# A change to a kernel

A Trainium2 kernel in raw Bass. Each change is traced through the code before it is run; then its result is given, and at the end why.

## The inputs

From the reference program:

~~~python
kernel_name = 'mk_prb_d1_jaxref_r8_77c25b'
~~~

The reference program's inputs, by name, type and shape:

~~~text
L0_attn_source: float32 [32, 256, 128]
L0_attn_Wq: float32 [16, 128, 64]
L0_attn_bq: float32 [16, 64]
L0_attn_Wk: float32 [16, 128, 64]
L0_attn_bk: float32 [16, 64]
L0_attn_Wv: float32 [16, 128, 64]
L0_attn_bv: float32 [16, 64]
L0_attn_Wc: float32 [1024, 128]
L0_attn_bc: float32 [128]
L0_ffn_gate_w: float32 [8, 128]
L0_ffn_gate_b: float32 [8]
L0_ffn_w1: float32 [8, 256, 128]
L0_ffn_b1: float32 [8, 256]
L0_ffn_w3: float32 [8, 256, 128]
L0_ffn_b3: float32 [8, 256]
L0_ffn_w2: float32 [8, 128, 128]
L0_ffn_b2: float32 [8, 128]
L0_ffn_sw1: float32 [256, 128]
L0_ffn_sb1: float32 [256]
L0_ffn_sw3: float32 [256, 128]
L0_ffn_sb3: float32 [256]
L0_ffn_sw2: float32 [128, 128]
L0_ffn_sb2: float32 [128]
~~~

## The kernel

This version passes the check below. Parts that the changes do not touch are left out, as marked.

~~~python
from contextlib import ExitStack
import numpy as np
import concourse.bass as bass
from concourse import mybir
ALU = mybir.AluOpType
ACT = mybir.ActivationFunctionType
AX = mybir.AxisListType
F32 = mybir.dt.float32
F32R = mybir.dt.float32r
I32 = mybir.dt.int32
U32 = mybir.dt.uint32
P = 128
H, DK = 16, 64
PAIRS = H // 2
STEPS = PAIRS
E = 8
NE = E + 1
# ... lines 18 to 25 left out
R_PER_SEQ = STEPS - 2
def is_int(v):
    return isinstance(v, int)
def units_before(b):
    if is_int(b) and b <= FIRST_R:
        return 2 * b
    if is_int(b) and b > END_R:
        return 2 * FIRST_R + STEPS * (END_R - FIRST_R) + 2 * (b - END_R)
    return STEPS * b - (STEPS - 2) * FIRST_R
# ... lines 35 to 52 left out
class Unit:
    def __init__(self, b, s, end):
        if s < 0:
            b, s = b - 1, s + STEPS
        routing = not is_int(b) or FIRST_R <= b < END_R
        there = not is_int(b) or 0 <= b < end
        self.shared = there and s < 2
        self.routed = there and s >= 2 and routing
        self.there = self.shared or self.routed
        self.tt, self.j, self.b = s, s - 2, b
        self.q = s % 2
        if self.there:
            self.n = units_before(b) + s
        if self.routed:
            self.r = R_PER_SEQ * (b - FIRST_R) + self.j
def build(nc, source, Wq, bq, Wk, bk, Wv, bv, Wc, bc, gate_w, gate_b, w1, b1, w3, b3, w2, b2,
          sw1, sb1, sw3, sb3, sw2, sb2, out):
    B, L, D = source.shape
    assert D == P and L == 2 * P
    KT = L // P
    TILES = B * KT
# ... lines 74 to 78 left out
    SCALE = float(DK) ** -0.5
    QCOLS = [L - P * kt for kt in range(KT)]
    QOFF = [sum(QCOLS[:kt]) for kt in range(KT)]
    SW = sum(QCOLS)
    HALF_SEQS = B // HALVES
# ... lines 84 to 87 left out
    STATS_PARTS = [slice(0, 2 * GROUP * STATS_FIRST), slice(2 * GROUP * STATS_FIRST, TILES)]
# ... lines 89 to 92 left out
    xnT_dram = nc.dram_tensor("xnT_dram", (B, P, 2 * L), F32).ap()
    xn_dram = nc.dram_tensor("xn_dram", (TOKENS + P, P), F32).ap()
    sum_dram = nc.dram_tensor("sum_dram", (TOKENS + P, P), F32).ap()
    bias_dram = nc.dram_tensor("bias_dram", (NE, 2, 2 * P), F32).ap()
    slots_dram = [nc.dram_tensor(f"slots_dram{h}", (P * RT, 2), I32).ap() for h in range(HALVES)]
    ctx = ExitStack()
    with ctx:
        def sb(name, shape, dt=F32):
            return ctx.enter_context(nc.sbuf_tensor(name, shape, dt))
# ... lines 102 to 105 left out
        ident = sb("ident", [P, P])
        mask = sb("mask", [P, L])
        ones2 = sb("ones2", [P, P], F32R)
        before_f = sb("before_f", [P, P])
        before = sb("before", [P, P], F32R)
        ones = sb("ones", [P, P], F32R)
        zeros = sb("zeros", [P, P])
        wqkv = [sb(f"wqkv{part}", [P, 3, H * DK], F32R) for part in range(2)]
        w13 = [sb(f"w13{part}", [P, NE * 4 * P], F32R) for part in range(2)]
        w2T = sb("w2T", [P, NE * P])
        wc = sb("wc", [P, PAIRS, P])
        gateT = [sb(f"gateT{part}", [P, E], F32R) for part in range(2)]
        b13 = sb("b13", [P, NE * 4 * P])
        b2r = sb("b2r", [P, NE * P], F32R)
        bv_bb = sb("bv_bb", [P, H * DK])
        bqk = sb("bqk", [P, 2, PAIRS])
        gate_bb = sb("gate_bb", [P, E])
# ... lines 123 to 130 stand in the diff
        moments = sb("moments", [P, TILES, 2])
        rstd = sb("rstd", [P, TILES])
        xg = sb("xg", [P, 2, GROUP, P])
        xnT = [sb(f"xnT{part}", [P, 2, GROUP * P], F32R) for part in range(2)]
        logits = sb("logits", [P, TILES, E])
        first_key = sb("first_key", [P, E])
        restart = sb("restart", [P, E, HT])
        tile_no = sb("tile_no", [P, RT])
        token_no = sb("token_no", [P, TILES], I32)
        score = sb("score", [P, HT, E])
# ... lines 141 to 149 left out
        per_e_i = sb("per_e_i", [P, E], I32)
        end_cmp = raw[:, 3, 0:RT * E].rearrange("p (j e) -> p j e", e=E)
        slot_i = [sb(f"slot_i{k}", [P, HT], I32) for k in range(3)]
        slot_f = [sb(f"slot_f{k}", [P, HT]) for k in range(2)]
        pairs = sb("pairs", [P, HALVES, 2, HT, 2], I32)
        slot_row = sb("slot_row", [P, HALVES, 2, HT], U32)
        tile_e = sb("tile_e", [P, RT])
        tile_expert = sb("tile_expert", [P, HALVES * RT], I32)
        slots = sb("slots", [P, HALVES * RT, 2], I32)
        xT = [sb(f"xT{par}", [P, 2, L], F32R) for par in range(2)]
# ... lines 160 to 171 stand in the diff
        xuT = [sb(f"xuT{part}", [P, 2, P], F32R) for part in range(2)]
        hb = sb("hb", [P, 4 * P])
        hgl = sb("hgl", [P, 2, 2 * P])
        gmin = sb("gmin", [P, 2, P])
        lclip = sb("lclip", [P, 2, P])
        th = sb("th", [P, 2, P])
        tg = sb("tg", [P, 2, P])
# ... lines 179 to 184 stand in the diff
        zeroed = sem("zeroed")
        zeroed_dve = sem("zeroed_dve")
        consts = sem("consts")
        bias_raw_in = sem("bias_raw_in")
        bias_hi = sem("bias_hi")
        bias_lo = sem("bias_lo")
        bias_in = sem("bias_in")
        bias_ordered = sem("bias_ordered")
        bias_in_dram = sem("bias_in_dram")
        b13_in = [sem(f"b13_in_{name}") for name in ("shared", "routed")]
# ... lines 195 to 236 left out
        rdenom_done = sem("rdenom_done")
        v_proj = sem("v_proj")
        v_biased = sem("v_biased")
        v_scaled = sem("v_scaled")
        av_done = sem("av_done")
        heads_ready = sem("heads_ready")
# ... lines 243 to 247 left out
        xuT_done = sem("xuT_done")
        xuT_hi = sem("xuT_hi")
        xuT_lo = sem("xuT_lo")
# ... lines 251 to 257 left out
        a_ready = sem("a_ready")
        aT_done = sem("aT_done")
        aT_ready = sem("aT_ready")
# ... lines 261 to 266 left out
        def unit(b, s):
            return Unit(b, s, B)
        def group_at(b, s, late):
            if not is_int(b):
                return None
            k = STEPS * b + s - late
            g = k // 2 + 1
            return g if k >= 0 and k % 2 == 0 and g < GROUPS else None
        def half_at(b, s, late):
            if not is_int(b):
                return None
            for h in range(HALVES):
                if STEPS * b + s == 2 * (GROUPS // HALVES * (h + 1) - 2) + 3 + late:
# ... lines 280 to 285 left out
        def stats_at(b, s):
            k = STEPS * b + s if is_int(b) else 0
            return STATS_FIRST + k // 2 if k % 2 and k // 2 < GROUPS // 2 - STATS_FIRST else None
        w13_steps = (3, 4, 6, 11, 12, 14, 19, 20)
        def w13_at(b, s):
            return w13_steps.index(STEPS * b + s) if is_int(b) and STEPS * b + s in w13_steps else None
# ... lines 292 to 294 left out
        def normalise(eng, g):
            eng.wait_ge(rstd_done, 2 if g < 2 * STATS_FIRST else 4)
            eng.wait_ge(xg_in[g % 2], 16 * (g // 2 + 1))
            for t in range(GROUP):
                n = g * GROUP + t
                ins = eng.tensor_scalar(xg[:, g % 2, t, :], xg[:, g % 2, t, :], moments[:, n, 0:1], rstd[:, n:n + 1],
                                        ALU.subtract, ALU.mult)
            ins.then_inc(xn_done[g > 0], 1)
        block = ctx.enter_context(nc.Block())
        def main_loop(eng, sequence):
            for i in range(B // 2):
# ... lines 306 to 308 left out
        def _(sp):
# ... lines 310 to 312 left out
            raw13, raw2 = bias13_raw, bias2[0]
            for w, (routed, shared) in enumerate(((b1, sb1), (b3, sb3))):
                sp.dma_start(raw13[w * NE:w * NE + E, :], routed).then_inc(bias_raw_in, 16)
                sp.dma_start(raw13[w * NE + E:w * NE + NE, :], shared.rearrange("(a f) -> a f", a=1)).then_inc(bias_raw_in, 16)
            sp.dma_start(raw2[0:E, :], b2).then_inc(bias_raw_in, 16)
            sp.dma_start(raw2[E:NE, :], sb2.rearrange("(a f) -> a f", a=1)).then_inc(bias_raw_in, 16)
            for i, w in enumerate((Wq, Wk, Wv)):
                sp.dma_start(raw[:, i, :].rearrange("p (h k) -> p h k", h=H), w.rearrange("h d k -> d h k")).then_inc(raw_qkv_in, 16)
            def load_w13(e):
                for w, (routed, shared) in enumerate(((w1, sw1), (w3, sw3))):
                    src = routed[e] if e < E else shared
# ... lines 324 to 330 left out
            sp.dma_start(gate_bb[:, :], gate_b.rearrange("(a e) -> a e", a=1).to_broadcast([P, E])).then_inc(small_in, 16)
            for k, bias in enumerate((bc, sb2)):
                sp.dma_start(out_bias[:, k, :], bias.rearrange("(a e) -> a e", a=1).to_broadcast([P, P])).then_inc(small_in, 16)
            sp.dma_start(bv_bb[:, :], bv.rearrange("h k -> (h k)").rearrange("(a n) -> a n", a=1).to_broadcast([P, H * DK])).then_inc(small_in, 16)
            load_x(1)
            sp.wait_ge(bias_ordered, 1)
            for w in range(2):
                sp.dma_start(bias_dram[:, w, :], bias13[w * NE:(w + 1) * NE, :]).then_inc(bias_in_dram, 16)
            def spread_bias(e0, e1):
                src = bias_dram[e0:e1].rearrange("e w f -> (e w f)").rearrange("(a n) -> a n", a=1)
                sp.dma_start(b13[:, e0 * 4 * P:e1 * 4 * P], src.to_broadcast([P, (e1 - e0) * 4 * P])).then_inc(b13_in[e0 == 0], 16)
# ... lines 342 to 344 left out
            for part, row in enumerate((0, 32)):
                sp.dma_start(b2r[row:row + 1, :].bitcast(F32).rearrange("p (e d) -> p e d", e=NE), bias2[1 + part][:, :].bitcast(F32)).then_inc(bias_in, 16)
            sp.wait_ge(bias_in_dram, 32)
            spread_bias(E, NE)
# ... lines 349 to 354 left out
            def store_xnT(g):
                sp.wait_ge(xnT_lo, g + 1)
                for part in range(2):
                    n = GROUP // KT
                    dst = xnT_dram[g * n:(g + 1) * n].rearrange("s p (a l) -> p s a l", a=2)[:, :, part]
                    sp.dma_start(dst, xnT[part][:, g % 2].bitcast(F32).rearrange("p (s l) -> p s l", l=L)).then_inc(xnT_stored[g % 2], 16)
# ... lines 361 to 363 left out
            def copy_out(lo, hi):
                def rows(t):
                    return t[lo:hi].rearrange("(a r) d -> a (r d)", a=P)
                sp.dma_start(rows(out_rows), rows(sum_dram)).then_inc(out_stored, 16)
# ... lines 368 to 381 left out
            for b in range(FIRST_R):
                for s in range(STEPS):
# ... lines 384 to 393 left out
                    if STEPS * b + s in range(6, 10):
                        init_sum(STEPS * b + s - 6)
                    if STEPS * b + s == 16:
# ... lines 397 to 404 left out
                sp.wait_ge(v_proj, PAIRS // 2 * (b + 1))
                g = (b + 2) // (GROUP // KT)
                sp.wait_ge(xnT_stored[g % 2], 32 * (g // 2 + 1))
                load_seq(b + 2, b % 2)
            def reload(i0, i1):
                with sp.Fori(i0, i1) as i:
                    for par in range(2):
                        sp.wait_ge(v_proj, PAIRS // 2 * (2 * i + par + 1))
# ... lines 413 to 422 left out
            reload(done_in // 2 + 1, B // 2 - 1)
            sp.wait_ge(added, 16 * (add_index_of_seq(END_R - 1) + 1))
            copy_out(TOKENS // HALVES, END_R * L)
            sp.wait_ge(added, 16 * (add_index_of_seq(B - 1) + 1))
            copy_out(END_R * L, TOKENS)
            sp.wait_ge(out_stored, 48)
        @block.gpsimd
        def _(pool):
            pool.memset(b2r[:, :].bitcast(F32), 0.0).then_inc(zeroed, 1)
            pool.memset(ident[:, :], 0.0).then_inc(zeroed, 1)
# ... lines 433 to 435 left out
            pool.affine_select(out=ident[:, :], in_=ident[:, :], compare_op=ALU.not_equal, fill=1.0, base=0,
# ... lines 437 to 462 left out
            def gather(u):
# ... lines 464 to 470 left out
                if not is_int(u.r) or u.r >= 2:
                    pool.wait_ge(xuT_done, u.r - 1)
# ... lines 473 to 475 left out
                pool.indirect_dma_start(out=xu[:, u.j % 2, :], out_offset=None, in_=xn_dram[:, :],
# ... lines 477 to 483 left out
            def add_tile(u):
# ... lines 485 to 487 left out
                pool.indirect_dma_start(out=sum_dram[:, :], out_offset=bass.IndirectOffsetOnAxis(ap=slot[:, u.j, 0:1].bitcast(U32), axis=0),
                                        in_=yu[:, u.q, :], in_offset=None, compute_op=ALU.add).then_inc(added, 16)
            def add_seq(b, par):
                pool.wait_ge(y_ready, b + 1)
                apart(pool)
                before_add(add_index_of_seq(b))
                pool.dma_start(sum_dram[bass.ds(b * L, L)].rearrange("(t p) d -> p t d", p=P), yout[par][:, :, :],
                               accum_op=ALU.add).then_inc(added, 16)
            def sequence(i, par):
                b = 2 * i + par
                for s in range(STEPS):
# ... lines 499 to 506 stand in the diff
                        add_tile(u)
                    if s == 3 and not (is_int(b) and b == 0):
                        add_seq(b - 1, 1 - par)
                    for part in range(2 * SCATTER_STEPS):
                        h = half_at(b, s, SCATTERS_LATE + part)
                        if h is not None:
                            scatter_slots(h, part, STEPS * (FIRST_R - b) - s + part)
            main_loop(pool, sequence)
            add_seq(B - 1, 1)
        @block.scalar
        def _(act):
# ... lines 518 to 521 left out
            def split_w13(e, bank):
                act.wait_ge(wT_done, 1 if e == E else e + 2)
                for w in range(2):
                    ins = act.activation(w13[0][:, (4 * e + 2 * w) * P:(4 * e + 2 * w + 2) * P].rearrange("p (two j) -> p two j", two=2),
                                         bank[:, 2 * P * w:2 * P * (w + 1)].rearrange("p (j two) -> p two j", two=2), ACT.Copy)
                ins.then_inc(wT_hi, 1)
            def halve_w2(e, n, bank, k):
                act.wait_ge(w2T_done, k)
                act.activation(w2T[:, e * P:(e + n) * P], bank[:, 0:n * P], ACT.Copy, scale=0.5).then_inc(w2T_ready, 1)
            def take_root(part):
                act.wait_ge(moments_done, part + 1)
                cols = STATS_PARTS[part]
                act.activation(rstd[:, cols], rstd[:, cols], ACT.Sqrt).then_inc(std_done, 1)
# ... lines 535 to 538 left out
            for i in range(3):
                act.activation(wqkv[0][:, i, :], raw[:, i, :], ACT.Copy).then_inc(qkv_hi, 1)
            split_w13(E, p_s[0])
            halve_w2(E, 1, p_h, 1)
            act.activation(gateT[0][:, :], p_h[:, P:P + E], ACT.Copy).then_inc(gate_hi, 1)
            def split_xnT(g):
                act.wait_ge(xnT_done, g + 1)
                if g >= 2:
                    act.wait_ge(xnT_stored[g % 2], 32 * (g // 2))
                act.activation(xnT[0][:, g % 2, :], p_t[:, :], ACT.Copy).then_inc(xnT_hi, 1)
            def copy_logits(g):
                act.wait_ge(gate_done, g + 1)
                act.activation(logits[:, g * GROUP:(g + 1) * GROUP, :].rearrange("p t e -> p (t e)"), p_t[:, 0:GROUP * E],
                               ACT.Copy).then_inc(logits_ready, 1)
            def qk_evac(b, p):
                act.wait_ge(qk_proj, PAIRS * b + p + 1)
                for j in range(2):
# ... lines 556 to 569 stand in the diff
                if not (is_int(b) and b == 0 and p < 2):
                    act.wait_ge(wc_done, PAIRS * b + p - 1)
# ... lines 572 to 578 stand in the diff
            def evac_aT(u):
                act.wait_ge(aT_done, u.n + 1)
                act.activation(aT[:, u.q, :], p_t[:, P:2 * P], ACT.Copy).then_inc(aT_ready, 1)
            def weigh(u):
                act.wait_ge(yu_done, u.r + 1)
                if not is_int(u.r) or u.r >= 2:
                    b, j = (u.b, u.j - 2) if u.j >= 2 else (u.b - 1, u.j + R_PER_SEQ - 2)
                    act.wait_ge(added, 16 * (add_index_of_tile(b, j) + 1))
                act.activation(yu[:, u.q, :], p_t[:, 2 * P:3 * P], ACT.Copy, scale=weight_of_slot[:, u.j, :]).then_inc(yu_ready, 1)
            def sequence(i, par):
                b = 2 * i + par
                for s in range(STEPS):
                    if s + 1 < PAIRS:
# ... lines 592 to 605 stand in the diff
                        halve_w2(4 * w2_at(b, s), 4, p_h, w2_at(b, s) + 2)
                    exps(b, s, 1)
                    if unit(b, s).there:
                        tanh(unit(b, s))
                    if unit(b, s - 2).routed:
                        weigh(unit(b, s - 2))
                    g = group_at(b, s, 1)
                    if g is not None:
                        split_xnT(g)
                    g = group_at(b, s, 2)
# ... lines 616 to 623 left out
                    if h is not None:
                        act.wait_ge(gate_sub, h + 1)
                        act.activation(score[:, :, :], score[:, :, :], ACT.Exp).then_inc(gate_exp, 1)
            split_xnT(0)
            act.wait_ge(xnT_hi, 1)
            for par in range(2):
                act.activation(xT[par][:, 0, :], xnT[0][:, 0, par * L:(par + 1) * L].bitcast(F32), ACT.Copy).then_inc(first_xT, 1)
# ... lines 631 to 634 left out
            heads_evac(B - 1, PAIRS - 2)
            heads_evac(B - 1, PAIRS - 1)
        @block.tensor
        def _(pe):
# ... lines 639 to 642 left out
            def turn_w13(e, bank):
# ... lines 644 to 646 left out
                for w in range(2):
                    for u in range(2):
                        ins = pe.transpose(bank[:, (2 * w + u) * P:(2 * w + u + 1) * P], w13_raw(e)[:, w, u, :], ident[:, :])
                ins.then_inc(wT_done, 1)
            def turn_w2(k):
                pe.wait_ge(raw_w2_in, 16)
                for e in range(4):
                    ins = pe.transpose(p_h[:, e * P:(e + 1) * P], w2_raw[:, 4 * k + e, :], ident[:, :])
# ... lines 655 to 658 left out
            pe.transpose(p_h[:, 0:P], sw2_raw, ident[:, :])
            pe.transpose(p_h[:, P:P + E], gate_raw, ident[0:E, 0:E]).then_inc(w2T_done, 1)
            def wait_turned(b, s):
                if STEPS * b + s >= 1:
                    pe.wait_ge(aT_ready, units_before(b) + min(s, 2))
            def turn_xn(g, b, s):
# ... lines 665 to 668 left out
                for t in range(GROUP):
                    ins = pe.transpose(p_t[:, t * P:(t + 1) * P], xg[:, g % 2, t, :], ident[:, :])
                ins.then_inc(xnT_done, 1)
            def gate(g, b, s):
                pe.wait_ge(xnT_lo, g + 1)
                wait_turned(b, s)
                for t in range(GROUP):
                    cols = slice(t * P, (t + 1) * P)
                    ins = three(p_t[:, t * E:(t + 1) * E], [xnT[k][:, g % 2, cols] for k in range(2)],
                                [gateT[k][:, :] for k in range(2)], start=True, stop=True, skip_group_check=True)
                ins.then_inc(gate_done, 1)
            def count_tokens(h, b):
                pe.wait_ge(h_biased, units_before(b + 1))
                pe.wait_ge(wT_lo, NE)
                pe.wait_ge(rt, RT_STEPS * h + RT_CHOSEN)
                m = chosen[:, :, :].rearrange("p t e -> p (t e)")
                pe.matmul(p_h[:, 0:HT * E], before[:, :], m, start=True, stop=True, skip_group_check=True)
# ... lines 686 to 693 stand in the diff
                if u.tt == 0 and is_int(u.b) and 0 < u.b <= 3:
                    pe.wait_ge(wT_lo, sum(k < STEPS * u.b for k in w13_steps) + 1)
                for h in range(HALVES):
                    if u.tt == 0 and is_int(u.b) and h in [half_at(u.b - 1, s, 6) for s in range(2, STEPS)]:
                        pe.wait_ge(rt, RT_STEPS * h + RT_COUNTED)
                if u.shared:
                    stat = [xT[par][:, k, u.tt * P:(u.tt + 1) * P] for k in range(2)]
                    w = [w[:, E * 4 * P:] for w in w13]
                else:
                    pe.wait_ge(xuT_lo, u.r + 1)
                    stat = [xuT[k][:, u.q, :] for k in range(2)]
                    at = bass.ds(expert[u.j] * (4 * P), 4 * P)
                    w = [w[:, at] for w in w13]
                three(p_h[:, :], stat, w, start=True, stop=True).then_inc(h_done, 1)
            def unit_turn(u, b, s):
                pe.wait_ge(a_ready, u.n + 1)
                g = group_at(b, s, 2)
                if g is not None:
                    pe.wait_ge(xnT_lo, g + 1)
                g = group_at(b, s, 3)
                if g is not None:
# ... lines 715 to 726 stand in the diff
                else:
                    at = bass.ds(expert[u.j] * P, P)
                    dst = p_t[:, 2 * P:3 * P]
                    pe.matmul(dst, aT[:, u.q, :], w2T[:, at], start=True, stop=False, skip_group_check=True)
                    pe.matmul(dst, ones2[:, :], b2r[:, at], start=False, stop=True, skip_group_check=True).then_inc(yu_done, 1)
            def project_qk(b, p, par):
                if p == 0:
                    if is_int(b) and b < 2:
                        pe.wait_ge(first_xT, 4)
                    else:
                        pe.wait_ge(xT_in[par], 16 * ((b - par) // 2) if is_int(b) else 8 * (b - par))
                if not (is_int(b) and b == 0 and p == 0):
                    pe.wait_ge(qk_ready, PAIRS * b + p)
                for j in range(2):
                    ins = three(p_qk[:, j * L:(j + 1) * L], [w[:, j, p * P:(p + 1) * P] for w in wqkv],
                                [xT[par][:, k, :] for k in range(2)], start=True, stop=True)
                ins.then_inc(qk_proj, 1)
            def scores(b, p):
                pe.wait_ge(qk_ready, PAIRS * b + p + 1)
                if not (is_int(b) and b == 0 and p == 0):
                    pe.wait_ge(masked, 2 * (PAIRS * b + p))
                for kt in range(KT):
                    for hh in range(2):
                        rows = slice(DK * hh, DK * (hh + 1))
                        ins = pe.matmul(p_s[hh][:, QOFF[kt]:QOFF[kt] + QCOLS[kt]],
                                        qk[rows, p % 2, 1, kt * P:(kt + 1) * P], qk[rows, p % 2, 0, kt * P:L],
                                        start=True, stop=True, skip_group_check=True)
                        if kt == KT - 1:
                            ins.then_inc(scores_done, 1)
            def project_v(b, g, par):
                if not (is_int(b) and b == 0 and g == 0):
                    pe.wait_ge(v_biased, PAIRS // 2 * b + g)
                cols = slice(g * 2 * P, (g + 1) * 2 * P)
                for kt in range(KT):
                    dst = p_v[:, kt * 2 * P:(kt + 1) * 2 * P]
# ... lines 762 to 778 stand in the diff
                pe.wait_ge(heads_ready, PAIRS * b + p + 1)
                if p == 0 and not (is_int(b) and b == 0):
                    pe.wait_ge(y_ready, b)
                for tt in range(KT):
                    ins = pe.matmul(p_acc[:, tt * P:(tt + 1) * P], headsT[:, p % 2, tt * P:(tt + 1) * P], wc[:, p, :],
                                    start=(p == 0 and tt == 0), stop=False, skip_group_check=True)
                ins.then_inc(wc_done, 1)
            def pair_before(b, s, late):
                if s >= late:
                    return b, s - late
                return None if is_int(b) and b == 0 else (b - 1, s - late + PAIRS)
# ... lines 790 to 792 left out
            def sequence(i, par):
                b = 2 * i + par
                r0 = R_PER_SEQ * (b - FIRST_R)
                for s in range(STEPS):
                    scores(b, s)
                    h = half_at(b, s, 6)
                    if h is not None:
                        count_tokens(h, b)
                    u, out_u, nxt = unit(b, s), unit(b, s - 2), unit(b, s + 1)
                    if s + 1 == STEPS or not nxt.routed:
                        nxt = None
                    if u.routed:
                        if is_int(u.r) and u.r % RT == 0:
                            pe.wait_ge(rt, RT_STEPS * (u.r // RT + 1))
# ... lines 807 to 812 stand in the diff
                        pe.wait_ge(h_biased, units_before(b + 1))
                        turn_w2(w2_at(b, s))
                    if w13_at(b, s) is not None:
                        pe.wait_ge(w2T_ready, min(b, 1) + 2)
                        turn_w13(w13_at(b, s), p_h)
                    if s + 2 < PAIRS:
# ... lines 819 to 828 stand in the diff
                        project_v(b + 1, 0, 1 - par)
                    if pair_before(b, s, 2):
# ... lines 831 to 838 stand in the diff
                    g = group_at(b, s, 2)
                    if g is not None:
                        gate(g, b, s)
            turn_xn(0, 0, 0)
            pe.wait_ge(weights_ready, 2)
            project_qk(0, 0, 0)
            project_v(0, 0, 0)
            project_qk(0, 1, 0)
            pe.wait_ge(weights_ready, 3)
            gate(0, 0, 0)
# ... lines 849 to 856 stand in the diff
            dve.memset(zeros[:, :], 0.0).then_inc(zeroed_dve, 1)
            dve.memset(ones2[:, :].bitcast(F32), 0.0).then_inc(zeroed_dve, 1)
            dve.wait_ge(zeroed_dve, 2)
            for row in (0, 32):
                dve.memset(ones2[row:row + 1, :].bitcast(F32), 1.0)
            dve.memset(ones[:, :].bitcast(F32), 1.0)
            for e in range(E):
                dve.memset(first_key[:, e:e + 1], float(E - e))
            dve.memset(restart[:, :, 1:], 1.0)
            dve.memset(restart[:, :, 0:1], 0.0).then_inc(weights_ready, 1)
            dve.wait_ge(bias_raw_in, 16 * 6)
            dve.tensor_copy(bias13[:, :].rearrange("p (two j) -> p two j", two=2),
                            bias13_raw[:, :].rearrange("p (j two) -> p two j", two=2)).then_inc(bias_ordered, 1)
            dve.tensor_copy(bias2[1][:, :], bias2[0][:, :]).then_inc(bias_hi, 1)
            dve.wait_ge(bias_hi, 1)
            dve.tensor_tensor(bias2[2][:, :], bias2[0][:, :], bias2[1][:, :].bitcast(F32), ALU.subtract).then_inc(bias_lo, 1)
            dve.wait_ge(consts, 3)
            dve.tensor_copy(before[:, :], before_f[:, :])
# ... lines 875 to 883 left out
            def add_eps(part):
                dve.wait_ge(rstd_done, 2 * part + 1)
                cols = STATS_PARTS[part]
                dve.tensor_scalar(rstd[:, cols], moments[:, cols, 1], EPS, None, ALU.add).then_inc(moments_done, 1)
            def invert_std(part):
                dve.wait_ge(std_done, part + 1)
                cols = STATS_PARTS[part]
                dve.reciprocal(rstd[:, cols], rstd[:, cols]).then_inc(rstd_done, 1)
                dve.wait_ge(rstd_done, 2 * part + 2)
            def split_w13(e, bank):
                dve.wait_ge(wT_hi, 1 if e == E else e + 2)
                for w in range(2):
                    def halves(t):
                        return t[:, (4 * e + 2 * w) * P:(4 * e + 2 * w + 2) * P].rearrange("p (two j) -> p two j", two=2)
                    ins = dve.tensor_tensor(halves(w13[1]), bank[:, 2 * P * w:2 * P * (w + 1)].rearrange("p (j two) -> p two j", two=2),
                                            halves(w13[0]).bitcast(F32), ALU.subtract)
# ... lines 900 to 906 left out
            for i in range(3):
                dve.wait_ge(qkv_hi, i + 1)
                ins = dve.tensor_tensor(wqkv[1][:, i, :], raw[:, i, :], wqkv[0][:, i, :].bitcast(F32), ALU.subtract)
            ins.then_inc(weights_ready, 1)
            def split_xnT(g):
# ... lines 912 to 914 left out
                dve.tensor_tensor(xnT[1][:, g % 2, :], p_t[:, :], xnT[0][:, g % 2, :].bitcast(F32), ALU.subtract).then_inc(xnT_lo, 1)
# ... lines 916 to 920 left out
            def over_experts(t):
                return t[:, :].unsqueeze(2).to_broadcast([P, HT, E])
            def subtract_max(h):
# ... lines 924 to 926 left out
                dve.tensor_tensor(score[:, :, :], lg, over_experts(red[0]), ALU.subtract).then_inc(gate_sub, 1)
            def gate_softmax(h):
# ... lines 929 to 931 left out
                then(dve.reciprocal(red[1][:, :], red[0][:, :]))
                then(dve.tensor_tensor(score[:, :, :], score[:, :, :], over_experts(red[1]), ALU.mult))
                then(dve.tensor_tensor(ranked[:, :, :], score[:, :, :], gate_bb[:, :].unsqueeze(1).to_broadcast([P, HT, E]), ALU.add))
            def choose(h, c):
                keys = first_key[:, :].unsqueeze(1).to_broadcast([P, HT, E])
                then(dve.tensor_reduce(red[0][:, :], ranked[:, :, :], AX.X, ALU.max))
                then(dve.tensor_tensor(scratch[:, :, :], ranked[:, :, :], over_experts(red[0]), ALU.is_equal))
                then(dve.tensor_tensor(scratch[:, :, :], scratch[:, :, :], keys, ALU.mult))
                then(dve.tensor_reduce(red[0][:, :], scratch[:, :, :], AX.X, ALU.max))
                then(dve.tensor_tensor(hit[c][:, :, :], keys, over_experts(red[0]), ALU.is_equal))
                if c == 0:
                    then(dve.scalar_tensor_tensor(out=ranked[:, :, :], in0=hit[0][:, :, :], scalar=MASKED, in1=ranked[:, :, :],
                                                  op0=ALU.mult, op1=ALU.add))
                then(dve.tensor_tensor(scratch[:, :, :], hit[c][:, :, :], score[:, :, :], ALU.mult))
# ... lines 946 to 954 left out
            def place(h):
                dve.wait_ge(counted, h + 1)
                then(dve.tensor_copy(count[:, :, :], p_h[:, HT * E:2 * HT * E].rearrange("p (t e) -> p e t", e=E)))
                then(dve.tensor_tensor_scan(upto[:, :, :].rearrange("p e t -> p (e t)"), restart[:, :, :].rearrange("p e t -> p (e t)"),
                                            count[:, :, :].rearrange("p e t -> p (e t)"), 0.0, ALU.mult, ALU.add))
# ... lines 960 to 963 left out
                then(dve.tensor_tensor_scan(per_e[2][:, :], per_e[1][:, :], per_e[0][:, :], 0.0, ALU.mult, ALU.add))
                then(dve.tensor_tensor(per_e[3][:, :], per_e[2][:, :], per_e[0][:, :], ALU.subtract))
                then(dve.tensor_scalar(per_e[3][:, :], per_e[3][:, :], float(P), None, ALU.mult))
                then(dve.tensor_tensor(upto[:, :, :], upto[:, :, :], count[:, :, :], ALU.subtract))
                then(dve.tensor_tensor(upto[:, :, :], upto[:, :, :], per_e[3][:, :].unsqueeze(2).to_broadcast([P, E, HT]), ALU.add))
# ... lines 969 to 971 left out
            def place_choice(h, c):
                then(dve.tensor_tensor(scratch[:, :, :], hit[c][:, :, :], ranked[:, :, :], ALU.mult))
# ... lines 974 to 977 left out
                then(dve.scalar_tensor_tensor(out=slot_row[:, h, c, :], in0=slot_i[1][:, :], scalar=float(RT), in1=slot_i[2][:, :],
                                              op0=ALU.mult, op1=ALU.add))
            def place_first(h):
                place_choice(h, 0)
            def place_second(h):
                place_choice(h, 1)
                then(dve.tensor_tensor(end_cmp[:, :, :], tile_no[:, :].unsqueeze(2).to_broadcast([P, RT, E]),
                                       per_e[2][:, :].unsqueeze(1).to_broadcast([P, RT, E]), ALU.is_ge))
# ... lines 986 to 989 left out
            def mask_and_max(b, p):
                for hh in range(2):
                    if hh == 0 and not (is_int(b) and b == 0 and p < 2):
                        dve.wait_ge(probs_ready, 2 * (PAIRS * b + p - 1))
                        apart(dve)
                    dve.wait_ge(scores_done, 2 * (PAIRS * b + p) + hh + 1)
                    apart(dve)
                    for kt in range(KT):
                        cols = slice(QOFF[kt], QOFF[kt] + QCOLS[kt])
                        ins = dve.tensor_tensor_reduce(out=masked_s[:, p % 2, hh, cols], in0=p_s[hh][:, cols],
                                                       in1=mask[:, 0:QCOLS[kt]], scale=-SCALE, scalar=-MASKED,
                                                       op0=ALU.add, op1=ALU.min, accum_out=neg_max[:, p % 2, hh, kt:kt + 1])
                    ins.then_inc(masked, 1)
            def bias_values(b, g):
                if not (is_int(b) and b == 0 and g == 0):
                    dve.wait_ge(v_scaled, PAIRS * b + 2 * g)
                dve.wait_ge(v_proj, PAIRS // 2 * b + g + 1)
                dve.tensor_tensor(vb[:, :, :], p_v[:, :].rearrange("p (t n) -> p t n", t=KT),
# ... lines 1008 to 1025 stand in the diff
                    dve.wait_ge(hgl_done, u.n)
                dve.wait_ge(h_done, u.n + 1)
                dve.tensor_tensor(hb[:, :], p_h[:, :], b13[:, at], ALU.add).then_inc(h_biased, 1)
                dve.wait_ge(h_biased, u.n + 1)
                dve.tensor_tensor(hgl[:, u.q, :], hb[:, 2 * P:4 * P], hb[:, 0:2 * P], ALU.mult).then_inc(hgl_done, 1)
            def unit_clip(u):
                dve.wait_ge(hgl_done, u.n + 1)
                dve.tensor_scalar(gmin[:, u.q, :], hgl[:, u.q, 0:P], LIMIT, None, ALU.min).then_inc(g_ready, 1)
                dve.tensor_scalar(lclip[:, u.q, :], hgl[:, u.q, P:2 * P], LIMIT, -LIMIT, ALU.min, ALU.max).then_inc(l_ready, 1)
            def unit_gate(u):
                dve.wait_ge(tanh_done, u.n + 1)
                dve.scalar_tensor_tensor(out=tg[:, u.q, :], in0=th[:, u.q, :], scalar=1.0, in1=gmin[:, u.q, :],
                                         op0=ALU.add, op1=ALU.mult).then_inc(tg_done, 1)
            def unit_linear(u):
# ... lines 1040 to 1042 left out
                dve.scalar_tensor_tensor(out=act_a[:, u.q, :], in0=lclip[:, u.q, :], scalar=1.0, in1=tg[:, u.q, :],
                                         op0=ALU.add, op1=ALU.mult).then_inc(a_ready, 1)
            def finish(b, par):
                dve.wait_ge(wc_done, PAIRS * (b + 1))
                if not (is_int(b) and b < 2):
                    dve.wait_ge(added, 16 * (add_index_of_seq(b - 2) + 1))
                dve.tensor_tensor(yout[par][:, :, :], p_acc[:, 0:L].rearrange("p (t d) -> p t d", t=KT),
                                  out_bias[:, 2, :].unsqueeze(1).to_broadcast([P, KT, P]), ALU.add).then_inc(y_ready, 1)
            def sequence(i, par):
                b = 2 * i + par
                for s in range(STEPS):
# ... lines 1054 to 1059 stand in the diff
                    if g is not None:
                        ins = statistics(g)
                        if g == GROUPS // 2 - 1:
                            ins.then_inc(rstd_done, 1)
                            add_eps(1)
                    if stats_at(b, s - 1) == GROUPS // 2 - 1:
                        invert_std(1)
                    u = unit(b, s)
                    expert = None
                    if u.routed:
                        if is_int(u.r) and u.r % RT == 0:
                            dve.wait_ge(rt, RT_STEPS * (u.r // RT + 1))
                        if is_int(u.r) and u.r == 0:
                            dve.wait_ge(b13_in[1], 16)
                        expert = dve.value_load(tile_expert[0:1, bass.ds(u.r, 1)], min_val=0, max_val=E - 1)
                    for late, stage in enumerate(routing_stages):
                        h = half_at(b, s, late)
                        if h is not None and stage:
                            stage(h)
                    if w13_at(b, s) is not None:
                        split_w13(w13_at(b, s), p_h)
                    if u.there:
# ... lines 1082 to 1094 stand in the diff
                        split_xnT(g)
            split_xnT(0)
            dve.wait_ge(xnT_lo, 1)
            for par in range(2):
                dve.tensor_copy(xT[par][:, 1, :], xnT[1][:, 0, par * L:(par + 1) * L].bitcast(F32)).then_inc(first_xT, 1)
            split_w13(E, p_s[0])
            dve.wait_ge(gate_hi, 1)
            dve.tensor_tensor(gateT[1][:, :], p_h[:, P:P + E], gateT[0][:, :].bitcast(F32), ALU.subtract).then_inc(weights_ready, 1)
            dve.wait_ge(small_in, 16 * SMALL)
# ... lines 1104 to 1109 stand in the diff
def kernel(**inputs):
    import numpy as np
    import concourse.bacc as bacc
    from concourse.bass_utils import run_bass_kernel_spmd
    nc = bacc.Bacc("TRN2", target_bir_lowering=False, num_devices=1)
    names = [f"L0_attn_{n}" for n in _INS[0]] + [f"L0_ffn_{n}" for n in _INS[1]]
    arrays = {f"in_{n}": np.ascontiguousarray(inputs[n]) for n in names}
    args = [nc.dram_tensor(n, a.shape, F32, kind="ExternalInput").ap() for n, a in arrays.items()]
    out = nc.dram_tensor("out_0", arrays["in_L0_attn_source"].shape, F32, kind="ExternalOutput").ap()
    build(nc, *args, out)
    return run_bass_kernel_spmd(nc, [arrays], core_ids=[0]).results[0]["out_0"]
~~~

## The check

Each version is built for the chip and then run in the instruction-level simulator with its race detector on. The run must end, and the outputs must be finite and agree with the reference within bounds. A version can fail by a data race, a semaphore race, a deadlock, NaN or inf, wrong values, a read of memory that it has not written, or a refusal by the build. The simulator fills memory that was never written with NaN and refuses most reads of bytes that still belong to an earlier tile.

## Change 1, to the kernel above

~~~diff
--- before.py
+++ after.py
@@ -123,8 +123,6 @@
         out_bias = sb("out_bias", [P, 3, P])
         raw = sb("raw", [P, 4, 1024])
         raw_first = sb("raw_first", [P, 2, P])
-        bias13_raw = sb("bias13_raw", [2 * NE, 2 * P])
-        bias13 = sb("bias13", [2 * NE, 2 * P])
         bias2 = [sb(f"bias2_{k}", [NE, P], F32R if k else F32) for k in range(3)]
         xs = sb("xs", [P, XS, 2 * GROUP, P])
         stats = sb("stats", [P, XS, 2 * GROUP, 6])
@@ -160,12 +158,12 @@
         yout = [sb(f"yout{par}", [P, KT, P]) for par in range(2)]
         qk = sb("qk", [P, 2, 2, L])
         masked_s = sb("masked_s", [P, 2, 2, SW])
-        probs = sb("probs", [P, 2, 2, SW])
+        probs = sb("probs", [P, 3, 2, SW])
         neg_max = sb("neg_max", [P, 2, 2, KT])
-        denom = sb("denom", [P, 2, KT, 2])
-        rdenom = sb("rdenom", [P, 2, KT, 2])
+        denom = sb("denom", [P, 3, KT, 2])
+        rdenom = sb("rdenom", [P, 3, KT, 2])
         vb = sb("vb", [P, KT, 2 * P])
-        vs = sb("vs", [P, 2, KT, P])
+        vs = sb("vs", [P, 3, KT, P])
         headsT = sb("headsT", [P, 2, L])
         slot = sb("slot", [P, R_PER_SEQ, 2], I32)
         xu = sb("xu", [P, 2, P])
@@ -179,6 +177,8 @@
         act_a = sb("act_a", [P, 2, P])
         aT = sb("aT", [P, 2, P])
         yu = sb("yu", [P, 2, P])
+        bias13_raw = xu[0:2 * NE].rearrange("p a d -> p (a d)")
+        bias13 = yu[0:2 * NE].rearrange("p a d -> p (a d)")
         p_qk, p_v, p_s0, p_s1, p_o, p_acc, p_h, p_t = [ps(n) for n in
             ("p_qk", "p_v", "p_s0", "p_s1", "p_o", "p_acc", "p_h", "p_t")]
         p_s = [p_s0, p_s1]
@@ -499,8 +499,8 @@
                     g = group_at(b, s, 0)
                     if g is not None:
                         normalise(pool, g)
-                    nxt = unit(b, s + 2)
-                    if s + 2 < STEPS and nxt.routed:
+                    nxt = unit(b, s + 3) if s + 3 < STEPS else unit(b + 1, s + 3 - STEPS)
+                    if nxt.routed:
                         gather(nxt)
                     u = unit(b, s - 3)
                     if u.routed:
@@ -556,14 +556,15 @@
                     ins = act.activation(qk[:, p % 2, j, :], p_qk[:, j * L:(j + 1) * L], ACT.Identity, bias=bqk[:, j, p:p + 1])
                 ins.then_inc(qk_ready, 1)
             def exps(b, p, hh):
-                if hh == 0 and not (is_int(b) and b == 0 and p < 2):
-                    act.wait_ge(av_done, PAIRS * b + p - 1)
+                n3 = (PAIRS * b + p) % 3
+                if hh == 0 and not (is_int(b) and b == 0 and p < 3):
+                    act.wait_ge(av_done, PAIRS * b + p - 2)
                 act.wait_ge(masked, 2 * (PAIRS * b + p) + hh + 1)
                 for kt in range(KT):
                     cols = slice(QOFF[kt], QOFF[kt] + QCOLS[kt])
-                    ins = act.activation(probs[:, p % 2, hh, cols], masked_s[:, p % 2, hh, cols], ACT.Exp,
+                    ins = act.activation(probs[:, n3, hh, cols], masked_s[:, p % 2, hh, cols], ACT.Exp,
                                          bias=neg_max[:, p % 2, hh, kt:kt + 1], scale=-1.0,
-                                         accum_out=denom[:, p % 2, kt, hh:hh + 1])
+                                         accum_out=denom[:, n3, kt, hh:hh + 1])
                 ins.then_inc(probs_ready, 1)
             def heads_evac(b, p):
                 act.wait_ge(av_done, PAIRS * b + p + 1)
@@ -572,7 +573,7 @@
                 act.activation(headsT[:, p % 2, :], p_o[:, 0:L], ACT.Copy).then_inc(heads_ready, 1)
             def split_xu(u):
                 act.wait_ge(xuT_done, u.r + 1)
-                act.activation(xuT[0][:, u.q, :], p_o[:, L:L + P], ACT.Copy).then_inc(xuT_hi, 1)
+                act.activation(xuT[0][:, u.q, :], p_t[:, 3 * P:4 * P], ACT.Copy).then_inc(xuT_hi, 1)
             def tanh(u):
                 act.wait_ge(g_ready, u.n + 1)
                 act.activation(th[:, u.q, :], gmin[:, u.q, :], ACT.Tanh, scale=ALPHA / 2).then_inc(tanh_done, 1)
@@ -592,14 +593,14 @@
                         qk_evac(b, s + 1)
                     elif not (is_int(b) and b == B - 1):
                         qk_evac(b + 1, 0)
-                    if not (is_int(b) and b == 0 and s < 2):
-                        heads_evac(*((b, s - 2) if s >= 2 else (b - 1, s - 2 + PAIRS)))
                     exps(b, s, 0)
                     if unit(b, s - 1).there:
                         evac_aT(unit(b, s - 1))
                     u = unit(b, s + 1)
                     if s + 1 < STEPS and u.routed:
                         split_xu(u)
+                    if not (is_int(b) and b == 0 and s < 2):
+                        heads_evac(*((b, s - 2) if s >= 2 else (b - 1, s - 2 + PAIRS)))
                     if w13_at(b, s) is not None:
                         split_w13(w13_at(b, s), p_h)
                     if w2_at(b, s) is not None:
@@ -686,8 +687,7 @@
                 pe.matmul(p_h[:, HT * E:2 * HT * E], ones[:, :], m, start=True, stop=True, skip_group_check=True).then_inc(counted, 1)
             def turn_xu(u, b, s):
                 pe.wait_ge(xu_in[u.j % 2], 16 * ((u.r - u.j % 2) // 2 + 1) if is_int(u.r) else 8 * (u.r - u.j % 2) + 16)
-                pe.wait_ge(heads_ready, PAIRS * b + s - 1)
-                pe.transpose(p_o[:, L:L + P], xu[:, u.j % 2, :], ident[:, :]).then_inc(xuT_done, 1)
+                pe.transpose(p_t[:, 3 * P:4 * P], xu[:, u.j % 2, :], ident[:, :]).then_inc(xuT_done, 1)
             def unit_in(u, par):
                 if not (is_int(u.n) and u.n == 0):
                     pe.wait_ge(h_biased, u.n)
@@ -715,12 +715,16 @@
                     pe.wait_ge(logits_ready, g + 1)
                 if unit(b, s - 3).routed:
                     pe.wait_ge(yu_ready, unit(b, s - 3).r + 1)
+                if u.routed:
+                    pe.wait_ge(xuT_lo, u.r + 1)
                 pe.transpose(p_t[:, P:2 * P], act_a[:, u.q, :], ident[:, :]).then_inc(aT_done, 1)
             def unit_out(u, b, s):
                 pe.wait_ge(aT_ready, u.n + 1)
-                nxt = unit(b, s - 1)
+                nxt, turned = unit(b, s - 1), unit(b, s + 1)
                 if nxt.there:
                     pe.wait_ge(aT_ready, nxt.n + 1)
+                if s + 1 < STEPS and turned.routed:
+                    pe.wait_ge(xuT_lo, turned.r + 1)
                 if u.shared:
                     pe.matmul(p_acc[:, u.tt * P:(u.tt + 1) * P], aT[:, u.q, :], w2T[:, E * P:], start=False, stop=False,
                               skip_group_check=True)
@@ -762,17 +766,15 @@
                     ins = three(dst, [xT[par][:, k, kt * P:(kt + 1) * P] for k in range(2)],
                                 [w[:, 2, cols] for w in wqkv], start=True, stop=True)
                 ins.then_inc(v_proj, 1)
-            def values(b, p, turned):
+            def values(b, p):
                 pe.wait_ge(v_scaled, PAIRS * b + p + 1)
-                if turned and turned.routed:
-                    pe.wait_ge(xuT_lo, turned.r + 1)
                 if not (is_int(b) and b == 0 and p == 0):
                     pe.wait_ge(heads_ready, PAIRS * b + p)
                 for kt in range(KT):
                     for hh in range(2):
                         rows = slice(DK * hh, DK * (hh + 1))
-                        ins = pe.matmul(p_o[rows, kt * P:L], vs[:, p % 2, kt, rows],
-                                        probs[:, p % 2, hh, QOFF[kt]:QOFF[kt] + QCOLS[kt]],
+                        ins = pe.matmul(p_o[rows, kt * P:L], vs[:, (PAIRS * b + p) % 3, kt, rows],
+                                        probs[:, (PAIRS * b + p) % 3, hh, QOFF[kt]:QOFF[kt] + QCOLS[kt]],
                                         start=(kt == 0), stop=(kt == KT - 1), skip_group_check=True)
                 ins.then_inc(av_done, 1)
             def out_projection(b, p):
@@ -807,6 +809,12 @@
                         load_expert(u.r, u.j)
                     if out_u.routed and s < 2:
                         load_expert(out_u.r, out_u.j)
+                    if pair_before(b, s, 2):
+                        values(*pair_before(b, s, 2))
+                    if unit(b, s - 1).there:
+                        unit_turn(unit(b, s - 1), b, s)
+                    if nxt:
+                        turn_xu(nxt, b, s)
                     if u.there:
                         unit_in(u, par)
                     if w2_at(b, s) is not None:
@@ -819,10 +827,6 @@
                         project_qk(b, s + 2, par)
                     elif not (is_int(b) and b == B - 1):
                         project_qk(b + 1, s + 2 - PAIRS, 1 - par)
-                    if nxt:
-                        turn_xu(nxt, b, s)
-                    if unit(b, s - 1).there:
-                        unit_turn(unit(b, s - 1), b, s)
                     if s % 2 and s + 1 < STEPS:
                         project_v(b, (s + 1) // 2, par)
                     elif s % 2 and not (is_int(b) and b == B - 1):
@@ -831,8 +835,6 @@
                         out_projection(*pair_before(b, s, 2))
                     if out_u.there:
                         unit_out(out_u, b, s)
-                    if pair_before(b, s, 1):
-                        values(*pair_before(b, s, 1), nxt)
                     g = group_at(b, s, 1)
                     if g is not None:
                         turn_xn(g, b, s)
@@ -849,8 +851,9 @@
             pe.wait_ge(bias_in, 16 * 2)
             pe.wait_ge(small_in, 16 * SMALL)
             main_loop(pe, sequence)
+            values(B - 1, PAIRS - 2)
             out_projection(B - 1, PAIRS - 2)
-            values(B - 1, PAIRS - 1, None)
+            values(B - 1, PAIRS - 1)
             out_projection(B - 1, PAIRS - 1)
         @block.vector
         def _(dve):
@@ -1008,18 +1011,20 @@
                                   bv_bb[:, g * 2 * P:(g + 1) * 2 * P].unsqueeze(1).to_broadcast([P, KT, 2 * P]), ALU.add).then_inc(v_biased, 1)
             def invert_denom(b, p):
                 dve.wait_ge(probs_ready, 2 * (PAIRS * b + p) + 2)
-                dve.reciprocal(rdenom[:, p % 2], denom[:, p % 2]).then_inc(rdenom_done, 1)
+                n3 = (PAIRS * b + p) % 3
+                dve.reciprocal(rdenom[:, n3], denom[:, n3]).then_inc(rdenom_done, 1)
             def scale_values(b, p):
                 dve.wait_ge(rdenom_done, PAIRS * b + p + 1)
                 dve.wait_ge(v_biased, PAIRS // 2 * b + p // 2 + 1)
-                if not (is_int(b) and b == 0 and p < 2):
-                    dve.wait_ge(av_done, PAIRS * b + p - 1)
-                dve.tensor_tensor(vs[:, p % 2].rearrange("p t (h k) -> p t h k", h=2),
+                n3 = (PAIRS * b + p) % 3
+                if not (is_int(b) and b == 0 and p < 3):
+                    dve.wait_ge(av_done, PAIRS * b + p - 2)
+                dve.tensor_tensor(vs[:, n3].rearrange("p t (h k) -> p t h k", h=2),
                                   vb[:, :, :].rearrange("p t (h k) -> p t h k", h=4)[:, :, 2 * (p % 2):2 * (p % 2) + 2, :],
-                                  rdenom[:, p % 2].unsqueeze(3).to_broadcast([P, KT, 2, DK]), ALU.mult).then_inc(v_scaled, 1)
+                                  rdenom[:, n3].unsqueeze(3).to_broadcast([P, KT, 2, DK]), ALU.mult).then_inc(v_scaled, 1)
             def split_xu(u):
                 dve.wait_ge(xuT_hi, u.r + 1)
-                dve.tensor_tensor(xuT[1][:, u.q, :], p_o[:, L:L + P], xuT[0][:, u.q, :].bitcast(F32), ALU.subtract).then_inc(xuT_lo, 1)
+                dve.tensor_tensor(xuT[1][:, u.q, :], p_t[:, 3 * P:4 * P], xuT[0][:, u.q, :].bitcast(F32), ALU.subtract).then_inc(xuT_lo, 1)
             def unit_product(u, expert):
                 at = slice(E * 4 * P, NE * 4 * P) if u.shared else bass.ds(expert * (4 * P), 4 * P)
                 if not (is_int(u.n) and u.n == 0):
@@ -1054,6 +1059,10 @@
                     mask_and_max(b, s)
                     if s == 2 and not (is_int(b) and b == 0):
                         finish(b - 1, 1 - par)
+                    if s or b:
+                        before = (b, s - 1) if s else (b - 1, PAIRS - 1)
+                        invert_denom(*before)
+                        scale_values(*before)
                     if s % 2 == 0:
                         bias_values(b, s // 2)
                     g = stats_at(b, s)
@@ -1082,13 +1091,9 @@
                         unit_product(u, expert)
                     if s + 1 < STEPS and unit(b, s + 1).routed:
                         split_xu(unit(b, s + 1))
-                    invert_denom(b, s)
                     if u.there:
                         unit_clip(u)
-                    scale_values(b, s)
-                    if u.there:
                         unit_gate(u)
-                    if u.there:
                         unit_linear(u)
                     g = group_at(b, s, 1)
                     if g is not None:
@@ -1104,6 +1109,8 @@
             dve.tensor_tensor(out_bias[:, 2, :], out_bias[:, 0, :], out_bias[:, 1, :], ALU.add)
             dve.wait_ge(b13_in[0], 16)
             main_loop(dve, sequence)
+            invert_denom(B - 1, PAIRS - 1)
+            scale_values(B - 1, PAIRS - 1)
             finish(B - 1, 1)
 _INS = ["source", "Wq", "bq", "Wk", "bk", "Wv", "bv", "Wc", "bc"], ["gate_w", "gate_b", "w1", "b1", "w3", "b3", "w2", "b2",
         "sw1", "sb1", "sw3", "sb3", "sw2", "sb2"]
~~~

### Trace

1. Hunks in order.
- SBUF: `bias13_raw` and `bias13` lose their tensors. `probs`, `denom`, `rdenom` and `vs` go from 2 to 3 slots.
- `bias13_raw` and `bias13` become views of partitions 0 to 17 of `xu` and `yu`.
- Pool: `gather` runs three steps ahead instead of two, across the sequence border.
- ACT: `exps` uses slot `n3` and `av_done` one later. `split_xu` reads `p_t[:, 3 * P:4 * P]`. `heads_evac` moves behind `split_xu`.
- PE: `turn_xu` writes `p_t` columns 384 to 511 instead of `p_o` and loses its `heads_ready` wait. `unit_turn` and `unit_out` gain `xuT_lo` waits. `values` runs two steps late and loses its `turned` wait. The step order becomes values, `unit_turn`, `turn_xu`, `unit_in`.
- PE tail: `values` for the last two pairs.
- DVE: `invert_denom` and `scale_values` move to the next step with 3 slots. `split_xu` reads `p_t`. A tail pair is added.

2. Space. With L = 256, SW = 256 + 128 = 384. `probs` grows by 2·384·4 = 3072 bytes per partition, `vs` by 1024, and `denom` and `rdenom` by 16 each. The two bias tensors return 2·1024. The net is 2080 bytes, a small growth; the total cannot be formed from the printed lines.

3. Are the aliased bytes free in time? `raw13` is filled by SP DMAs, the DVE copies it after `bias_raw_in` reaches 96 and raises `bias_ordered`, and SP stores `bias13` only after that. SP waits `bias_in_dram` 32 before `spread_bias`, and the DVE waits `b13_in[0]` 16 before its main loop, so `weigh` writes `yu` far later. The first `gather` into `xu` comes at s = 7 of sequence FIRST_R − 1 and needs slots that the DVE's routing computes in its loop, although the gather's first waits are left out. The views are 18 × 256, the shape of the old tensors.

4. Three slots. For n = 8b + p, `exps` waits `av_done` ≥ n − 2, so values of pair n − 3 are done. For n = 3 that is 1, pair 0, slot 0. `scale_values` has the same wait for `vs`. `values` waits `v_scaled` ≥ n + 1, which follows `rdenom_done` and `probs_ready` ≥ 2n + 2, so `probs` is covered too. `denom[n3]` is rewritten behind the same `av_done`, after the old reciprocal. Pair 8 lands in slot 2, pair 7 in slot 1, and both sides use `PAIRS * b + p`. These slots agree.

5. Does the later `values` deadlock? PE at step s runs `values` for s − 2. It needs `v_scaled` from the start of DVE step s − 1 and `heads_ready` from ACT step s − 1. ACT step s − 1 needs `unit_turn` and `turn_xu` of PE step s − 1 first, which are earlier in PE order. `bias_values` at s = 2 waits `v_scaled` ≥ 8b + 2, and pair 1 is now scaled just before it. No cycle shows. The tails cover pairs 6 and 7 of the last sequence, and the DVE tail scales pair 7.

6. Gather distance. At step s the gather for unit s + 3 waits `xuT_done` ≥ r − 1, so the tile r − 2, unit s + 1, has been turned at PE step s. At s = 7 the next tile is j = 0 of the following sequence, and r − 2 is unit 6, turned at step 5. Slot j = 0 was last used by `add_tile` at s = 5. Whether that add has completed depends on lines left out in `gather`, `add_tile` and `before_add`, so this is left open.

7. The bank `p_t` now holds four uses in routed steps: `unit_turn` writes 128 to 255, `unit_out` writes 256 to 383, `turn_xu` writes 384 to 511, and the ACT and DVE read each of them. The Trainium skill's PSUM page says that two engines on the same bank and quadrant at once collide even at disjoint columns, reads against TensorE writes included. Each PE write must therefore follow every outstanding read of the bank.

8. `unit_turn` for unit s − 1 against `split_xu` of unit s, from step s − 1. The new wait `pe.wait_ge(xuT_lo, u.r + 1)` names unit s − 1, which `unit_in` had already waited for. Is unit s open? In steady state `unit_out` at step s − 1 waits `xuT_lo` for `turned = unit(b, s - 1 + 1)`, which covers it. At sequence FIRST_R, s = 2, no `unit_out` ran at step 1, because unit (FIRST_R − 1, 7) is not there. There `a_ready` for unit 1 comes from `unit_linear`, issued on the DVE after `split_xu(unit(b, s + 1))`. The DVE queue is strict FIFO, so the read precedes that increment. The read by `weigh` of unit s − 3 is closed by `yu_ready`.

9. `unit_out` for unit s − 2 against earlier reads. It waits `aT_ready` for unit s − 1 and `xuT_lo` for unit s + 1. Both outstanding readers of this step are named, so this write is ordered.

10. `turn_xu` for unit s + 1 against `evac_aT` of unit s − 1. PE order is now:
`unit_turn(unit(b, s - 1), b, s)`, then `turn_xu(nxt, b, s)`.
The first ends in `.then_inc(aT_done, 1)`. The ACT then passes `act.wait_ge(aT_done, u.n + 1)` and reads `p_t[:, P:2 * P]`, raising `aT_ready`. The second waits only for `xu_in[u.j % 2]` and writes `p_t[:, 3 * P:4 * P]`. Is there an `aT_ready` wait between? The function's two lines are printed whole and contain none; the removed line was `heads_ready`, which concerned `p_o`.

11. Could `xu_in` imply the evacuation? The gather for unit s + 1 was issued at Pool step s − 2, after `xuT_done` ≥ r − 1, a tile turned at PE step s − 2. That says nothing about `aT_ready` of a unit turned at step s. The same order also lacks a route from ACT step s: `exps(b, s, 0)` and `evac_aT` raise nothing that PE waits for between the two transposes.

12. Run at b = FIRST_R, s = 1. Unit (b, 0) is shared and there, so `unit_turn` writes columns 128 to 255 over all 128 partitions and `aT_done` becomes n + 1. `nxt` is unit (b, 2), j = 0, r = 0, and `turn_xu` waits `xu_in[0]` ≥ 16, gathered from Pool step 7 of the previous sequence, normally long complete. PE writes columns 384 to 511 while the ACT may be reading 128 to 255 in the same bank and quadrants. At s = 2 and onward to s = 6 the pair repeats in every routed sequence.

13. Before the change the transpose went to `p_o`, guarded by `heads_ready` before it and `xuT_lo` in `values` after it, and `unit_turn` came after it in another bank. The exposure is therefore made by the move of bank and of order. The other moved read, `heads_evac` from `p_o`, stays closed by `heads_ready` ≥ n in `values`.

14. Weighing: slots, tails and the wait graph hold on the printed lines. The unclosed access is the `turn_xu` write beside the `evac_aT` read of `p_t`, an unordered pair on one bank that recurs in each routed sequence. The slot reuse in `gather` is only possible and rests on unseen lines. The forecast is a data race in the form of a PSUM bank conflict, first met at step 1 of sequence FIRST_R.

Verdict before the run: it fails with a data race (chance of passing: 13 in 100).

### Result

The version failed with a data race.

~~~text
PsumBankConflict: PSUM bank conflict (core 0): Activation READ(p_t) and the earlier PE WRITE(p_t) both use PSUM bank 7, partitions 0-31, and nothing orders them: the earlier instruction is PE instruction #1313 and engine Activation is only synchronized with PE instructions through #1312.
Prior Instruction I-10132 :  PE Matmult wait:S[xu_in0]>=16 out=[dt.float32@p_t_set+384:[[512, 128], [1, 128]]] in=[dt.float32@ident_set:[[128, 128], [1, 128]], dt.float32@xu_set:[[256, 128], [1, 128]]] start_tensor_calc=True stop_tensor_calc=True is_transpose=True tile_size=(128, 128) tile_position=(0, 0)  update:S[xuT_done]++1
Current Instruction I-4131 : ACT Activation wait:S[aT_done]>=13 out=[dt.float32@aT_set:[[256, 128], [1, 128]]] in=[dt.float32@p_t_set+128:[[512, 128], [1, 128]], 0, 1, 0] func=ActivationFunctionType.Copy  update:S[aT_ready]++1
~~~

## Trying a fix

Step 10 found it. PE #1313 is the `turn_xu` write at `p_t` column 384; I-4131 is `evac_aT` reading column 128 on `aT_done>=13`. `turn_xu` must wait for `aT_ready` of unit s - 1; moving it before `unit_turn` would leave its own reads open.

~~~diff
--- before.py
+++ after.py
@@ -688,4 +688,7 @@
             def turn_xu(u, b, s):
                 pe.wait_ge(xu_in[u.j % 2], 16 * ((u.r - u.j % 2) // 2 + 1) if is_int(u.r) else 8 * (u.r - u.j % 2) + 16)
+                turned = unit(b, s - 1)
+                if turned.there:
+                    pe.wait_ge(aT_ready, turned.n + 1)
                 pe.transpose(p_t[:, 3 * P:4 * P], xu[:, u.j % 2, :], ident[:, :]).then_inc(xuT_done, 1)
             def unit_in(u, par):
~~~

The transpose now follows the `evac_aT` read. That read needs only `unit_turn`, the step's `scores` and earlier work, all ahead of `turn_xu`, so no cycle appears. `unit_out` already waits for `aT_ready` and `xuT_lo`. The main remaining risk is `gather` across the sequence border: slot reuse and the last loop pass rest on left-out lines, and the run stopped too early to test them. Chance of passing: 60 in 100.

The patched version passed the check.

The pass confirms that the `aT_ready` wait closes the reported pair, and no second fault showed; the patched version was not run on a chip. It cures the fault, at the price that `turn_xu` and the PE work behind it can no longer overlap `evac_aT`.

"would leave its own reads open" is false: ACT issues `evac_aT`, which waits on `aT_done`, before `split_xu`, so those reads follow `unit_turn` in either order.

## Why change 1 failed

The rule is on the Trainium skill's PSUM page: two engines on one bank × quadrant collide even at disjoint columns. A count that a reader waits for vouches for no TensorE write issued after the one that raised it. Before the change `turn_xu` wrote `p_o` under `heads_ready`.

On a chip, overlap raises PSUM_COLLISION and mostly corrupts the read; whether these two overlap in time there is not run.

The trace in hindsight. Steps 10 to 12 decided it, and the pair and the place that they predicted are the ones reported.

Step 7 is false twice. "four uses" is followed by three PE writes. "the ACT and DVE read each of them" is wrong: of those three, DVE reads only columns 384 to 511, in `split_xu`; ACT reads all three.

Steps 3 and 6 lean on left-out lines. The slot reuse left open in step 6 is unchanged in the patched version, whose patch does not touch `gather`, and that run reported no fault there.

To carry over. When a change moves a TensorE write into a PSUM bank that another engine reads or writes, check that a chain of waits and queue order puts each such access and each PE write to the same bank and quadrant one after the other, disjoint columns included.
